# Rebalancing the last layer's tail across engines: centring and roots, output scale, and integer-tile evacuation

A Trainium2 kernel in raw Bass, reviewed for correctness before it was run.

## The reference

~~~python
import numpy as np
import jax
import jax.numpy as jnp
def _softmax(x, axis=-1):
    return jax.nn.softmax(x, axis=axis)
def _gelu(x):
    return jax.nn.gelu(x, approximate=True)
def _silu(x):
    return jax.nn.silu(x)
def _sigmoid(x):
    return jax.nn.sigmoid(x)
def _layernorm(x, axis=-1, eps=1e-05):
    m = jnp.mean(x, axis=axis, keepdims=True)
    v = jnp.var(x, axis=axis, keepdims=True)
    return (x - m) / jnp.sqrt(v + eps)
def _scatter_add(tgt, idx, src, axis=0):
    return tgt.at[idx].add(src)
def _segment_sum(src, seg, n):
    return jax.ops.segment_sum(src, seg, n)
kernel_name = 'mk_xattn_ffn_d2_seqx_r4_0a30f8'
def setup_inputs(seed: int=0):
    np.random.seed(seed)
    _w = jnp.asarray
    def _rec_inputs():
        import jax
        import jax.numpy as jnp
        _rk = jax.random.key(seed)
        x = -0.0002928 + 1 * jax.random.normal(jax.random.fold_in(_rk, 1), (16, 112, 256), jnp.float32)
        _lenS = 112 - jax.random.randint(jax.random.fold_in(_rk, 7), (16,), 0, max(1, 112 // 4) + 1, jnp.int32)
        _lenS2 = 375 - jax.random.randint(jax.random.fold_in(_rk, 8), (16,), 0, max(1, 375 // 4) + 1, jnp.int32)
        _ctx_1024P = jax.random.normal(jax.random.fold_in(_rk, 11), (16, 16, 256), jnp.float32)
        _ctx_1024c = jax.random.dirichlet(jax.random.fold_in(_rk, 511), 0.3 * jnp.ones((16,), jnp.float32), (16, 375))
        _ctx_1024t = jnp.einsum('bsk,bkd->bsd', _ctx_1024c, _ctx_1024P)
        _ctx_1024t = _ctx_1024t * jax.lax.rsqrt(jnp.mean(jnp.square(_ctx_1024t)) + 1e-12) * 0.953939
        ctx_1024 = -1.39393e-06 + 0.999914 * (_ctx_1024t + 0.3 * jax.random.normal(jax.random.fold_in(_rk, 611), (16, 375, 256), jnp.float32))
        _validS = jnp.arange(112)[None, :] < _lenS[:, None]
        _validS2 = jnp.arange(375)[None, :] < _lenS2[:, None]
        _causal = jnp.tril(jnp.ones((112, 112), dtype=bool))
        mask_BxS_bk1 = jnp.broadcast_to(_validS[:, :], (16, 112))
        return (x, ctx_1024, mask_BxS_bk1)
    x, ctx_1024, mask_BxS_bk1 = _rec_inputs()
    def _L0_xattn_setup():
        import jax, jax.numpy as jnp
        import numpy as np
        HEADS = 16
        DIM_HEAD = 64
        SCALE = DIM_HEAD ** (-0.5)
        key = jax.random.key(seed)
        ks = jax.random.split(key, 7)
        b, n, m, d = (2, 512, 512, 256)
        inner = HEADS * DIM_HEAD
        patch_embed = jax.random.normal(ks[0], (b, n, d), dtype=jnp.float32)
        pixel_embed = jax.random.normal(ks[1], (b, m, d), dtype=jnp.float32)
        s = 1.0 / np.sqrt(d)
        Wq = jax.random.normal(ks[2], (d, inner), dtype=jnp.float32) * s
        Wk = jax.random.normal(ks[3], (d, inner), dtype=jnp.float32) * s
        Wv = jax.random.normal(ks[4], (d, inner), dtype=jnp.float32) * s
        Wo = jax.random.normal(ks[5], (inner, d), dtype=jnp.float32) * (1.0 / np.sqrt(inner))
        bo = jax.random.normal(ks[6], (d,), dtype=jnp.float32) * 0.01
        return {'patch_embed': patch_embed, 'pixel_embed': pixel_embed, 'Wq': Wq, 'Wk': Wk, 'Wv': Wv, 'Wo': Wo, 'bo': bo}
    _L0_xattn_all = _L0_xattn_setup()
    _L0_xattn_in = {k: v for k, v in _L0_xattn_all.items() if k in ('Wq', 'Wk', 'Wv', 'Wo', 'bo')}
    del _L0_xattn_all
    def _L0_ffn_setup():
        import jax, jax.numpy as jnp
        import numpy as np
        D_MODEL = 256
        HIDDEN = 1024
        N_ROUTING = 2
        key = jax.random.key(seed)
        ks = jax.random.split(key, 10)
        s = 0.02
        x = jax.random.normal(ks[0], (4, 1024, D_MODEL), dtype=jnp.float32)
        gate_w = jax.random.normal(ks[1], (N_ROUTING, D_MODEL), dtype=jnp.float32) * s
        w1 = jax.random.normal(ks[2], (N_ROUTING, D_MODEL, HIDDEN), dtype=jnp.float32) * s
        b1 = jax.random.normal(ks[3], (N_ROUTING, HIDDEN), dtype=jnp.float32) * s
        w2 = jax.random.normal(ks[4], (N_ROUTING, HIDDEN, D_MODEL), dtype=jnp.float32) * s
        b2 = jax.random.normal(ks[5], (N_ROUTING, D_MODEL), dtype=jnp.float32) * s
        sw1 = jax.random.normal(ks[6], (D_MODEL, HIDDEN), dtype=jnp.float32) * s
        sb1 = jax.random.normal(ks[7], (HIDDEN,), dtype=jnp.float32) * s
        sw2 = jax.random.normal(ks[8], (HIDDEN, D_MODEL), dtype=jnp.float32) * s
        sb2 = jax.random.normal(ks[9], (D_MODEL,), dtype=jnp.float32) * s
        return {'x': x, 'gate_w': gate_w, 'w1': w1, 'b1': b1, 'w2': w2, 'b2': b2, 'sw1': sw1, 'sb1': sb1, 'sw2': sw2, 'sb2': sb2}
    _L0_ffn_all = _L0_ffn_setup()
    _L0_ffn_in = {k: v for k, v in _L0_ffn_all.items() if k in ('gate_w', 'w1', 'b1', 'w2', 'b2', 'sw1', 'sb1', 'sw2', 'sb2')}
    del _L0_ffn_all
    def _L1_xattn_setup():
        import jax, jax.numpy as jnp
        import numpy as np
        B, S, D = (16, 512, 256)
        NEG_BIG = 1000000000.0
        key0 = jax.random.key(seed)
        kq, kk, kv, km = jax.random.split(key0, 4)
        query = jax.random.normal(kq, (B, S, D), dtype=jnp.float32)
        key = jax.random.normal(kk, (B, S, D), dtype=jnp.float32)
        value = jax.random.normal(kv, (B, S, D), dtype=jnp.float32)
        mask = jax.random.randint(km, (B, S), 0, 2).astype(jnp.bool_)
        return {'query': query, 'key': key, 'value': value, 'mask': mask}
    _L1_xattn_all = _L1_xattn_setup()
    _L1_xattn_in = {k: v for k, v in _L1_xattn_all.items() if k in ()}
    del _L1_xattn_all
    def _L1_ffn_setup():
        import jax, jax.numpy as jnp
        import numpy as np
        EPS = 1e-05
        key = jax.random.key(seed)
        kx, kw, kb = jax.random.split(key, 3)
        B, S, K, N = (8, 2048, 256, 256)
        x = jax.random.normal(kx, (B, S, K), dtype=jnp.float32)
        W = jax.random.normal(kw, (N, K), dtype=jnp.float32) * 0.02
        weight_scale = jnp.maximum(jnp.max(jnp.abs(W), axis=1, keepdims=True) / 127.0, EPS)
        weight_int8 = jnp.clip(jnp.round(W / weight_scale), -128, 127).astype(jnp.int8)
        bias = jax.random.normal(kb, (N,), dtype=jnp.float32) * 0.01
        return {'x': x, 'weight_int8': weight_int8, 'weight_scale': weight_scale, 'bias': bias}
    _L1_ffn_all = _L1_ffn_setup()
    _L1_ffn_in = {k: v for k, v in _L1_ffn_all.items() if k in ('weight_int8', 'weight_scale', 'bias')}
    del _L1_ffn_all
    return {'x': x, 'ctx_1024': ctx_1024, 'mask_BxS_bk1': mask_BxS_bk1, 'L0_xattn_Wq': _L0_xattn_in['Wq'], 'L0_xattn_Wk': _L0_xattn_in['Wk'], 'L0_xattn_Wv': _L0_xattn_in['Wv'], 'L0_xattn_Wo': _L0_xattn_in['Wo'], 'L0_xattn_bo': _L0_xattn_in['bo'], 'L0_ffn_gate_w': _L0_ffn_in['gate_w'], 'L0_ffn_w1': _L0_ffn_in['w1'], 'L0_ffn_b1': _L0_ffn_in['b1'], 'L0_ffn_w2': _L0_ffn_in['w2'], 'L0_ffn_b2': _L0_ffn_in['b2'], 'L0_ffn_sw1': _L0_ffn_in['sw1'], 'L0_ffn_sb1': _L0_ffn_in['sb1'], 'L0_ffn_sw2': _L0_ffn_in['sw2'], 'L0_ffn_sb2': _L0_ffn_in['sb2'], 'L1_ffn_weight_int8': _L1_ffn_in['weight_int8'], 'L1_ffn_weight_scale': _L1_ffn_in['weight_scale'], 'L1_ffn_bias': _L1_ffn_in['bias']}
def reference(x, ctx_1024, mask_BxS_bk1, L0_xattn_Wq, L0_xattn_Wk, L0_xattn_Wv, L0_xattn_Wo, L0_xattn_bo, L0_ffn_gate_w, L0_ffn_w1, L0_ffn_b1, L0_ffn_w2, L0_ffn_b2, L0_ffn_sw1, L0_ffn_sb1, L0_ffn_sw2, L0_ffn_sb2, L1_ffn_weight_int8, L1_ffn_weight_scale, L1_ffn_bias):
    import jax
    import jax.numpy as jnp
    def _L0_xattn_ref(patch_embed, pixel_embed, Wq, Wk, Wv, Wo, bo):
        import jax, jax.numpy as jnp
        import numpy as np
        HEADS = 16
        DIM_HEAD = 64
        SCALE = DIM_HEAD ** (-0.5)
        b, n, _ = patch_embed.shape
        h, dh = (HEADS, DIM_HEAD)
        q = patch_embed @ Wq
        k = pixel_embed @ Wk
        v = pixel_embed @ Wv
        q = q.reshape(b, n, h, dh)
        k = k.reshape(b, -1, h, dh)
        v = v.reshape(b, -1, h, dh)
        sim = jnp.einsum('bihd,bjhd->bhij', q, k) * SCALE
        attn = jax.nn.softmax(sim, axis=-1)
        out = jnp.einsum('bhij,bjhd->bihd', attn, v)
        out = out.reshape(b, n, h * dh)
        return out @ Wo + bo
    def _L0_ffn_ref(x, gate_w, w1, b1, w2, b2, sw1, sb1, sw2, sb2):
        import jax, jax.numpy as jnp
        import numpy as np
        D_MODEL = 256
        HIDDEN = 1024
        N_ROUTING = 2
        B, S, D = x.shape
        xf = x.reshape(-1, D)
        gate_scores = xf @ gate_w.T
        gate_probs = jax.nn.softmax(gate_scores, axis=-1)
        top1 = jnp.argmax(gate_probs, axis=-1)
        one_hot = jax.nn.one_hot(top1, N_ROUTING, dtype=xf.dtype)
        masked = xf[None, :, :] * one_hot.T[:, :, None]
        h = jax.nn.relu(jnp.einsum('end,edh->enh', masked, w1) + b1[:, None, :])
        expert_out = jnp.einsum('enh,ehd->end', h, w2) + b2[:, None, :]
        routing_output = expert_out.sum(axis=0)
        shared = jax.nn.relu(xf @ sw1 + sb1) @ sw2 + sb2
        return (routing_output + shared).reshape(B, S, D)
    def _L1_xattn_ref(query, key, value, mask):
        import jax, jax.numpy as jnp
        import numpy as np
        B, S, D = (16, 512, 256)
        NEG_BIG = 1000000000.0
        d = query.shape[-1]
        scale = 1.0 / jnp.sqrt(jnp.asarray(d, dtype=query.dtype))
        e = jnp.einsum('bid,bjd->bij', query, key) * scale
        m = mask.astype(query.dtype)[:, :, None]
        e = e - (1.0 - m) * NEG_BIG
        a = jax.nn.softmax(e, axis=-1)
        return jnp.einsum('bij,bjd->bid', a, value)
    def _L1_ffn_ref(x, weight_int8, weight_scale, bias):
        import jax, jax.numpy as jnp
        import numpy as np
        EPS = 1e-05
        B, S, K = x.shape
        x2 = x.reshape(-1, K)
        x_scale = jnp.maximum(jnp.abs(x2).max() / 127.0, EPS)
        x_int8 = jnp.clip(jnp.round(x2 / x_scale), -128, 127).astype(jnp.int8)
        acc_i32 = jax.lax.dot_general(x_int8, weight_int8.T, dimension_numbers=(((1,), (0,)), ((), ())), preferred_element_type=jnp.int32)
        out = acc_i32.astype(jnp.float32) * x_scale * weight_scale.T
        out = out + bias
        return out.reshape(B, S, -1)
    x = x + _L0_xattn_ref(_layernorm(x, axis=-1), ctx_1024, L0_xattn_Wq, L0_xattn_Wk, L0_xattn_Wv, L0_xattn_Wo, L0_xattn_bo)
    x = x + _L0_ffn_ref(_layernorm(x, axis=-1), L0_ffn_gate_w, L0_ffn_w1, L0_ffn_b1, L0_ffn_w2, L0_ffn_b2, L0_ffn_sw1, L0_ffn_sb1, L0_ffn_sw2, L0_ffn_sb2)
    x = x + _L1_xattn_ref(_layernorm(x, axis=-1), ctx_1024, ctx_1024, mask_BxS_bk1)
    x = x + _L1_ffn_ref(_layernorm(x, axis=-1), L1_ffn_weight_int8, L1_ffn_weight_scale, L1_ffn_bias)
    return x
_drawn_inputs = setup_inputs
def setup_inputs(seed=0):
    import zlib
    import numpy as np
    out = dict(_drawn_inputs(seed))
    spreads = {}
    factors = {'L0_xattn_bo': 5.261,
     'L0_ffn_b1': 6.048,
     'L0_ffn_sb1': 7.82,
     'L0_ffn_sb2': 3.414,
     'L1_ffn_bias': 7.477}
    for name, (base, spread) in spreads.items():
        noise = np.random.default_rng([zlib.crc32(name.encode()), seed]).standard_normal(out[name].shape)
        drawn = base * np.exp(spread * noise) if base else spread * noise
        out[name] = jnp.asarray(drawn.astype(out[name].dtype))
    for name, factor in factors.items():
        out[name] = (out[name] * factor).astype(out[name].dtype)
    return out
~~~

## The kernel before

This version passed the check below.

Parts that the change does not touch are left out, as marked.

~~~python
from contextlib import ExitStack
import concourse.bass as bass
from concourse import mybir
F32 = mybir.dt.float32
F32R = mybir.dt.float32r
BF16 = mybir.dt.bfloat16
I8 = mybir.dt.int8
U8 = mybir.dt.uint8
I32 = mybir.dt.int32
ALU = mybir.AluOpType
ACT = mybir.ActivationFunctionType
AX = mybir.AxisListType
P = 128
LN_EPS = 1e-5
QUANT_EPS = 1e-5
NEG_BIG = 1e9
QMAX = 127.0
ROUND_MAGIC = 1.5 * 2.0 ** 23
RSQRT_MAGIC = float(0x5F3759DF)
NORM_OPS = 13
SEED_OPS = 4
POOL_ROOTS = 2
# ... lines 23 to 27 left out
def build_program(nc, x, ctx_t, ctx_n, row_mask, wq, wk, wv, wo, bo, gate, ffn_up, ffn_b1, ffn_down, ffn_b2,
                  w_int8, w_scale, q_bias, out):
    S, B, D = x.shape
    KT = D // P
    C = ctx_n.shape[1]
    CP = C + C % 2
    JT = 3
    CJ = C // JT
    INNER = wq.shape[2]
    DH = 64
    H = INNER // DH
    HH = H // 2
    PAIRS = HH // 2
    HID = ffn_up.shape[3]
    MT = HID // P
    SCALE = DH ** -0.5
    XSCALE = D ** -0.5
    assert JT * CJ == C and CJ <= P and S <= P and INNER == 2 * 512 and H * S <= 4 * 512
    GB = 4
    NG = B // GB
    GT = GB * S
    QUAD = 4
    SMALL_LOADS = 4
    SLOTS = NG + 1
    ROWS = SLOTS * GT
    SHARED_W, FIRST_W, SECOND_W = 0, 1, 2
    SEGMENTS = [("shared", 0), ("shared", 1), ("slot", 0), ("slot", SLOTS - 1)] + \
               [("slot", i) for i in range(1, SLOTS - 1)] + [("shared", 2), ("shared", 3)]
    assert NG == 4
    NS = len(SEGMENTS)
    SLOT_ORDER = [i for kind, i in SEGMENTS if kind == "slot"]
    FIRST_SLOT = [kind for kind, _ in SEGMENTS].index("slot")
    CHOSEN = SLOTS - 2
# ... lines 61 to 65 left out
    with ExitStack() as ctx:
        def sb(name, shape, dt=F32, stack=ctx):
            return stack.enter_context(nc.sbuf_tensor(name, shape, dt))
        def sem(name):
            return ctx.enter_context(nc.semaphore(name))
        bank = [ctx.enter_context(nc.psum_tensor(f"bank{i}", [P, 512], F32)) for i in range(8)]
# ... lines 72 to 191 left out
        CENTRED = 4
# ... lines 193 to 203 left out
        NR = len(ring)
# ... lines 205 to 210 left out
        routed = nc.dram_tensor("routed", (ROWS, D), F32, kind="Internal").ap()
        answers = nc.dram_tensor("answers", (ROWS, D), F32, kind="Internal").ap()
# ... lines 213 to 263 left out
        sum_ready = sem("sum_ready")
        scattered = sem("scattered")
        total_ready = sem("total_ready")
        which_step = sem("which_step")
        which_ready = sem("which_ready")
        idle_step = sem("idle_step")
        idle_ready = sem("idle_ready")
        b2_ready = sem("b2_ready")
        rows_loaded = [sem(f"rows_loaded{i}") for i in range(2)]
        rows_turned = sem("rows_turned")
        rows_hi = sem("rows_hi")
        y_rows_ready = sem("y_rows_ready")
        stored = [sem(f"stored{i}") for i in range(2)]
        gathered = [sem(f"gathered{i}") for i in range(2)]
        y_merged = sem("y_merged")
        norm3_ready = sem("norm3_ready")
        root_ready = sem("root_ready")
        centred_ready = sem("centred_ready")
        last_centred = sem("last_centred")
        root_step = sem("root_step")
        late_loaded = sem("late_loaded")
        xs_step = sem("xs_step")
        xs_ready = sem("xs_ready")
        up_ready = sem("up_ready")
        relu_ready = sem("relu_ready")
        hid_rounded = sem("hid_rounded")
        hid_ready = sem("hid_ready")
        down_ready = sem("down_ready")
        y_ready = sem("y_ready")
        y_turned = sem("y_turned")
        y_added = sem("y_added")
        ring_n_loaded = [sem(f"ring_n_loaded{i}") for i in range(9)]
        ring_t_loaded = [sem(f"ring_t_loaded{i}") for i in range(9)]
        energy_ready = sem("energy_ready")
        masked_ready = sem("masked_ready")
        neg_ready = sem("neg_ready")
        p2_ready = sem("p2_ready")
# ... lines 301 to 304 left out
        x2_added = sem("x2_added")
        scale_step = sem("scale_step")
        all_max = sem("all_max")
        out_scale_ready = sem("out_scale_ready")
        extreme_step = sem("extreme_step")
        mask_ready = sem("mask_ready")
        ratio_ready = sem("ratio_ready")
        clip_ready = sem("clip_ready")
        own_ratio_ready = sem("own_ratio_ready")
        clipped = sem("clipped")
        xi_turned = sem("xi_turned")
        xi_t_ready = sem("xi_t_ready")
        acc_ready = sem("acc_ready")
        abs_zeroed = sem("abs_zeroed")
        ident_b_ready = sem("ident_b_ready")
        out_t_ready = sem("out_t_ready")
# ... lines 321 to 324 left out
        PAIR_UNIT, Q_UNIT, K_UNIT, V_UNIT = -1, 0, 1, 5
        COUNT_COL = D
        Y_OUT = 1
# ... lines 328 to 335 left out
        MISC_BANK, IDLE_BANK = bank[7], bank[6]
# ... lines 337 to 342 left out
        GROUP_BANKS = (bank[3], bank[4])
# ... lines 344 to 387 left out
        SCORE_BANKS, HEADS_BANK, TURN_BANK, SUM_BANK, TOKENS_BANK = bank[2:6], bank[6], bank[7], bank[0], bank[1]
# ... lines 389 to 397 left out
        PIECES = []
# ... lines 399 to 404 left out
        FFN_PIECE = len(PIECES)
# ... lines 406 to 411 left out
        EXPERT_PIECE = FFN_PIECE + 2
        CHOSEN_PIECE = len(PIECES)
# ... lines 414 to 418 left out
        SPLIT_AT = {}
# ... lines 420 to 425 left out
        HALF_AT = {1: ("wq", 0), 2: ("wq", 1), 3: ("wo", 0), 4: ("wo", 1), 4 * B - 6: ("up", 0), 4 * B - 5: ("up", 1)}
# ... lines 427 to 446 left out
        VECTOR_RATIOS = (2, 2, 2, GB)
        @block.sync
        def _(eng):
# ... lines 450 to 454 left out
            def load_wq(c):
                half = slice(512 * c, 512 * c + 512)
                eng.dma_start(wq_sb[:, :, half], wq[:, :, half]).then_inc(wq_loaded[c], 16)
            eng.dma_start(x_all[:, 0:GB, :], x[:, 0:GB, :]).then_inc(x_loaded[0], 16)
            eng.wait_ge(consts, 1)
            eng.dma_start(ctx_raw[:, :, 0:C], ctx_t[0]).then_inc(ctx_loaded, 16)
# ... lines 461 to 467 left out
            load_piece(3)
            eng.dma_start(x_all[:, GB:B, :], x[:, GB:B, :]).then_inc(x_loaded[1], 16)
            eng.wait_ge(ctx_split, 1)
            eng.dma_start(ctx_raw[:, :, 0:C], ctx_t[1]).then_inc(ctx_loaded, 16)
# ... lines 472 to 495 left out
            load_piece(EXPERT_PIECE + 1)
            eng.dma_start(wi_words[:, :, :], w_int8).then_inc(late_loaded, 16)
            for dest, src in ((ws_col, w_scale), (qb_col, q_bias)):
                eng.dma_start(dest[:, :], src.rearrange("(k p) -> p k", p=P),
                              allow_slow_non_contiguous=True).then_inc(late_loaded, 16)
            load_piece(EXPERT_PIECE + 2)
            def load_rows(k):
# ... lines 503 to 558 left out
            for i in range(NG):
                for j in range(2):
                    eng.wait_ge(result_ready, 2 * i + j + 1)
                    b = GB * i + 2 * j
                    eng.dma_start(out[:, b:b + 2, :], result[i][:, 2 * D * j:2 * D * j + 2 * D]
                                  .rearrange("s (g d) -> s g d", g=2)).then_inc(out_stored, 16)
            eng.wait_ge(out_stored, 16 * 2 * NG)
        @block.gpsimd
        def _(eng):
# ... lines 568 to 576 left out
            eng.memset(xn[1], 0.0).then_inc(blank_ready, 1)
            eng.memset(abs_row[:, :], 0.0).then_inc(abs_zeroed, 1)
            eng.memset(eps_col[:, :], LN_EPS).then_inc(abs_zeroed, 1)
            eng.memset(ones_b[:, :], 1.0).then_inc(pool_step, 1)
            eng.memset(upto[:, :], 1.0).then_inc(pool_step, 1)
# ... lines 582 to 590 left out
            def add_bo(b):
                eng.wait_ge(xn_ready[0], b + 1)
                eng.tensor_tensor(x_all[:, b, :], x_all[:, b, :], bo_row[:, :], ALU.add).then_inc(bo_added, 1)
            def batch(b, last=False):
                for c, u in ((0, 2 * b), (1, 2 * b + 1)):
# ... lines 596 to 629 left out
            for h in range(2):
                eng.wait_ge(stored[h], 16 * SLOTS)
            for g in range(NG):
                gather(g)
            for g in range(POOL_ROOTS, NG):
                cols = slice(GB * g, GB * g + GB)
                half, term, rstd = (t[:, cols] for t in (norm3.half, norm3.term, norm3.rstd))
                base = 14 * (g - POOL_ROOTS)
                eng.wait_ge(norm3.step, (2 * GB + NORM_OPS) * POOL_ROOTS + (2 * GB + SEED_OPS) * (g - POOL_ROOTS + 1))
                for i in range(3):
                    if i:
                        eng.wait_ge(root_step, base + 4 * i)
                    eng.tensor_tensor(term, rstd, rstd, ALU.mult).then_inc(root_step, 1)
                    eng.wait_ge(root_step, base + 4 * i + 1)
                    eng.tensor_tensor(term, term, half, ALU.mult).then_inc(root_step, 1)
                    eng.wait_ge(root_step, base + 4 * i + 2)
                    eng.tensor_scalar(term, term, 1.5, None, ALU.add).then_inc(root_step, 1)
                    eng.wait_ge(root_step, base + 4 * i + 3)
                    eng.tensor_tensor(rstd, rstd, term, ALU.mult).then_inc(root_step, 1)
                eng.wait_ge(root_step, base + 12)
                eng.tensor_tensor(term, norm3.moments[:, cols, 0], rstd, ALU.mult).then_inc(root_step, 1)
                eng.wait_ge(root_step, base + 13)
                eng.tensor_scalar(shift3[:, cols], term, -1.0, None, ALU.mult).then_inc(root_step, 1)
            eng.wait_ge(scale_step, 2)
            eng.partition_all_reduce(abs_all[:, :], abs_row[:, :], P, bass.bass_isa.ReduceOp.max).then_inc(all_max, 1)
            eng.wait_ge(late_loaded, 16 * 3)
            eng.wait_ge(scale_step, 4)
            eng.tensor_scalar(out_scale[:, :], ws_col[:, :], x_scale[:, 0:1], None, ALU.mult) \
               .then_inc(out_scale_ready, 1)
        @block.scalar
        def _(eng):
            def piece_hi(i, h=None):
                _, hi, _, place = PIECES[i]
                if i < FFN_PIECE:
                    eng.wait_ge(half_loaded[i], 16)
                    eng.activation(hi, place, ACT.Copy).then_inc(weights_hi, 1)
                else:
                    eng.wait_ge(*piece_loaded(i))
                    for k in range(2) if h is None else (h,):
                        eng.activation(piece_half(hi, k), piece_half(place, k), ACT.Copy).then_inc(weights_hi, 1)
            def tokens_out(which, b, psum):
                eng.wait_ge(xn_turned[which], b + 1)
                eng.activation(xn_t[:, :, b, :], psum[:, 0:KT * S].rearrange("p (k s) -> p k s", k=KT), ACT.Copy) \
                   .then_inc(xn_t_ready[which], 1)
            def pair_out(t, e):
                eng.wait_ge(xn_turned[0], t + 1)
                eng.activation(xq_hi[:, :, e * S:(e + 1) * S], TOKENS_BANK[:, 0:KT * S]
# ... lines 677 to 822 left out
            def relu(s, m):
# ... lines 824 to 829 left out
                bias = hidden_bias(s, m)
                o = eng.activation(hid[n % 2][:, :], bank[(n + 1) % 3][:, 0:GT], ACT.Relu, bias=bias)
                if not is_slot(s):
                    o = eng.activation(hid_hi[n % 3][:, :], bank[(n + 1) % 3][:, 0:GT], ACT.Relu, bias=bias)
                o.then_inc(relu_ready, 1)
            eng.wait_ge(mask_ready, 1)
# ... lines 836 to 863 left out
            def soft(t):
                j = t % HH
                eng.wait_ge(neg_ready, t + 1)
                eng.activation(attn_p[t % 2], energy[t % 2], ACT.Exp, bias=neg_max[:, j:j + 1],
                               accum_out=row_sum[:, j:j + 1]).then_inc(p2_ready, 1)
            def attn_out(t):
                eng.wait_ge(p2_turned, t + 1)
                eng.activation(attn_t[t % 2][:, :, :], turned_bank(t)[0:CJ, 0:JT * S]
                               .rearrange("p (j s) -> p j s", j=JT), ACT.Copy).then_inc(p2_t_ready, 1)
            def centre(t):
                eng.wait_ge(norm4.step, 2 * t + 3 if t < B - 2 else 2 * t + 2)
                if t >= CENTRED:
                    eng.wait_ge(extreme_step, t - CENTRED + 1)
                eng.activation(centred[t % CENTRED], x_all[:, t, :], ACT.Identity, scale=-1.0,
                               bias=norm4.moments[:, t, 0:1]).then_inc(centred_ready, 1)
            masked(0)
            y_out(NS - 1)
            for t in range(B):
                if t >= 1:
                    attn_out(t - 1)
                soft(t)
                if t % GB == 2 and t // GB + 1 < NG:
                    group_out(t // GB + 1)
                if t + 1 < B:
                    masked(t + 1)
                if t % GB < 2 and t // GB + 1 < NG:
                    normalise_group(t // GB + 1, t % GB)
                if t >= 5:
                    centre(t - 5)
            attn_out(B - 1)
            for t in range(B - 5, B - 1):
                centre(t)
            eng.wait_ge(abs_zeroed, 2)
            for cols in (slice(0, B - 4), slice(B - 4, B)):
                eng.wait_ge(norm4.step, min(2 * cols.stop + 1, 2 * B))
                eng.activation(norm4.var[:, cols], norm4.moments[:, cols, 1], ACT.Sqrt, bias=eps_col[0:S, 0:1]) \
                   .then_inc(root_ready, 1)
            def ratios(i):
                if i >= 2:
                    eng.wait_ge(clip_ready, i - 1)
                for j in range(VECTOR_RATIOS[i], GB):
                    b = GB * i + j
                    o = eng.activation(ratio[i % 2][:, j * D:(j + 1) * D], x_all[:, b, :], ACT.Identity,
                                       scale=ratio_scale[:, b:b + 1], bias=ratio_shift[:, b:b + 1])
                o.then_inc(ratio_ready, 1)
            def xi_out(i):
                eng.wait_ge(xi_turned, i + 1)
                if i >= 2:
                    eng.wait_ge(acc_ready, KT * (i - 1))
                eng.activation(xi_t[i % 2][:, :, :], bank_b[i % 2][:, 0:KT * GT]
                               .rearrange("p (k t) -> p k t", k=KT), ACT.Copy).then_inc(xi_t_ready, 1)
            def answers_out(i):
                for part in (slice(0, GT),) if i < NG - 1 else (slice(0, 2 * S), slice(2 * S, GT)):
                    for k in range(KT):
                        eng.wait_ge(acc_ready, KT * i + k + 1)
                        eng.activation(out_t[i][:, k, part], bank[2 * (i % 2) + k][:, part], ACT.Identity,
                                       scale=out_scale[:, k:k + 1], bias=qb_col[:, k:k + 1]).then_inc(out_t_ready, 1)
            eng.wait_ge(scale_step, 7)
            ratios(0)
            ratios(1)
            ratios(2)
            xi_out(0)
            xi_out(1)
            eng.wait_ge(out_scale_ready, 1)
            eng.wait_ge(late_loaded, 16 * 3)
            answers_out(0)
            xi_out(2)
            answers_out(1)
            xi_out(NG - 1)
            answers_out(NG - 2)
            answers_out(NG - 1)
        @block.vector
        def _(eng):
            def piece_lo(i, h=None):
                _, hi, lo, place = PIECES[i]
                if i < FFN_PIECE:
                    eng.wait_ge(weights_hi, i + 1)
                    eng.tensor_tensor(lo, place, hi.bitcast(F32), ALU.subtract).then_inc(weights_split, 1)
                else:
                    for k in range(2) if h is None else (h,):
                        eng.wait_ge(weights_hi, hi_halves(i) + k + 1)
                        o = eng.tensor_tensor(piece_half(lo, k), piece_half(place, k), piece_half(hi, k).bitcast(F32),
                                              ALU.subtract)
                        if k == 1:
                            o.then_inc(weights_split, 1)
                        elif i == FFN_PIECE + 1:
                            o.then_inc(down_half, 1)
            def ctx_rest(b, e):
                eng.wait_ge(ctx_rounded, b + 1)
                eng.tensor_tensor(ctx_lo[e][:, :, :], ctx_raw[:, :, :], ctx_hi[e][:, :, :].bitcast(F32), ALU.subtract) \
                   .then_inc(ctx_split, 1)
            def norm_stats(norm, j, b):
                eng.bn_stats(norm.stats[:, j, :], x_all[:, b, :]).then_inc(norm.step, 1)
            def norm_moments(norm, j):
                eng.bn_aggr(norm.moments[:, j, :], norm.stats[:, j, :]).then_inc(norm.step, 1)
            def norm_op(norm, base, i, cols):
                var, half, term, bits, rstd = (t[:, cols] for t in (norm.var, norm.half, norm.term, norm.bits,
                                                                    norm.rstd))
                if i != 1:
                    eng.wait_ge(norm.step, base + i)
                if i == 0:
                    o = eng.tensor_scalar(var, norm.moments[:, cols, 1], LN_EPS, None, ALU.add)
                elif i == 1:
                    o = eng.tensor_scalar(half, norm.moments[:, cols, 1], LN_EPS, -0.5, ALU.add, ALU.mult)
                elif i == 2:
                    o = eng.tensor_scalar(bits, var.bitcast(I32), 1, None, ALU.arith_shift_right)
                elif i == 3:
                    o = eng.tensor_scalar(bits, bits, -1.0, RSQRT_MAGIC, ALU.mult, ALU.add)
                elif cols == slice(0, 1):
                    if i % 3 == 1:
                        o = eng.tensor_scalar(term, rstd, rstd, None, ALU.mult)
# ... lines 975 to 982 left out
                else:
                    o = eng.scalar_tensor_tensor(out=rstd, in0=term, scalar=1.5, in1=rstd, op0=ALU.add, op1=ALU.mult)
                o.then_inc(norm.step, 1)
            def norm_batches(norm, base, first, n):
                for b in range(first, first + n):
                    norm_stats(norm, b, b)
                eng.wait_ge(norm.step, base + n)
                for b in range(first, first + n):
                    norm_moments(norm, b)
                for i in range(NORM_OPS):
                    norm_op(norm, base + 2 * n, i, slice(first, first + n))
                eng.wait_ge(norm.step, base + 2 * n + NORM_OPS)
            def gate_choice(b, rows):
                eng.wait_ge(xn_ready[1], b + 1)
# ... lines 997 to 1021 left out
            def pair_rest(t, e):
                eng.wait_ge(xn_t_ready[0], t + 1)
                cols = slice(e * S, (e + 1) * S)
                eng.tensor_tensor(xq_lo[:, :, cols], TOKENS_BANK[:, 0:KT * S].rearrange("p (k s) -> p k s", k=KT),
                                  xq_hi[:, :, cols].bitcast(F32), ALU.subtract).then_inc(xq_split, 1)
            def unit_lo(f, k, cf, odd):
                eng.wait_ge(hi_ready, f.hi_count(k))
# ... lines 1029 to 1051 left out
            def heads_rest(u):
                eng.wait_ge(heads_t_ready, u + 1)
                eng.tensor_tensor(heads_lo[:, :, :],
                                  HEADS_BANK[:, 0:PAIRS * S].rearrange("p (a s) -> p a s", a=PAIRS),
                                  heads_hi[:, :, :].bitcast(F32), ALU.subtract).then_inc(heads_split, 1)
            def x_update(b, u, psum):
                eng.wait_ge(wo_ready, u + 1)
# ... lines 1059 to 1067 left out
            def batch(pair, odd, first=False, last=False):
# ... lines 1069 to 1071 left out
                for c, u, project, bf, units, later_units in halves(pair, odd, last):
                    steps = later_units.steps()
                    for v in range(2):
# ... lines 1075 to 1093 left out
                        if c == 1 and v == 0 and not first and not last:
                            norm_stats(norm2, 0, b - 1)
                            eng.wait_ge(norm2.step, (2 + NORM_OPS) * (b - 1) + 1)
                        pair_rcp(visit, v, 0)
                        if turning:
# ... lines 1099 to 1103 left out
                        if half and half[0] != "up":
                            raw, hi, lo, rounded, split = attention_weights(half[0])
                            eng.wait_ge(rounded, half[1] + 1)
                            eng.tensor_tensor(piece_half(lo, half[1]), piece_half(raw, half[1]),
                                              piece_half(hi, half[1]).bitcast(F32), ALU.subtract).then_inc(split, 1)
                        if v == 1 and c == 0 and not last:
                            ctx_rest(b + 1, 1 - odd)
# ... lines 1111 to 1124 left out
                        if c == 1 and v == 1 and not first and not last:
                            eng.wait_ge(norm2.step, (2 + NORM_OPS) * (b - 1) + 2 + NORM_OPS)
                            if second_batch:
                                eng.wait_ge(blanked, 16)
# ... lines 1129 to 1156 left out
            def norm1_steps(steps):
                base, rest = 2 * GB + 2 * NORM_OPS, B - GB
                for n in steps:
# ... lines 1160 to 1164 left out
                    elif n == 6:
                        eng.wait_ge(norm1.step, base + rest)
                        for b in range(GB, B):
                            norm_moments(norm1, b)
                    else:
                        for i in range(3 * (n - 7), min(3 * (n - 7) + 3, NORM_OPS)):
                            norm_op(norm1, base + 2 * rest, i, slice(GB, B))
                        if n == 11:
                            eng.wait_ge(norm1.step, base + 2 * rest + NORM_OPS)
            norm_batches(norm1, 2 + NORM_OPS, 1, GB - 1)
            opening = Units(0, 0)
# ... lines 1176 to 1188 left out
            batch(B - 2, 0)
            eng.tensor_scalar(mask_bias[:, :], mask_u8, 1.0, NEG_BIG, ALU.subtract, ALU.mult).then_inc(mask_ready, 1)
            batch(B - 2, 1, last=True)
            piece_lo(FFN_PIECE + 1, 0)
# ... lines 1193 to 1197 left out
            LAST = slice(B - 2, B)
            def finish_attention(n):
# ... lines 1200 to 1202 left out
                if n == 1:
                    x_update(B - 1, 2 * B - 1, MISC_BANK)
                    eng.wait_ge(x_added, 2 * B)
                    norm_stats(norm2, 1, B - 1)
                    eng.wait_ge(norm2.step, base + 2)
                    for j in range(2):
                        norm_moments(norm2, j)
# ... lines 1210 to 1212 left out
                if n == 3:
                    eng.wait_ge(norm2.step, base + 4 + NORM_OPS)
                    eng.wait_ge(scattered, 16 * (B - 2))
                    for j in range(2):
# ... lines 1217 to 1225 left out
                if n == 5:
# ... lines 1227 to 1230 left out
                    eng.tensor_tensor(idle_pair[:, :, :, 1], idle_hid[:, :, :], idle_pair[:, :, :, 0].bitcast(F32),
                                      ALU.subtract).then_inc(idle_step, 1)
                if n == 5:
                    eng.wait_ge(chosen_ready, B - 1)
# ... lines 1235 to 1297 left out
            def norm3_moments(g):
                eng.wait_ge(norm3.step, norm3_base(g) + GB)
                for b in range(GB * g, GB * g + GB):
                    norm_moments(norm3, b)
            def norm3_ops(g, start, stop):
# ... lines 1303 to 1305 left out
                if stop >= NORM_OPS:
                    eng.wait_ge(norm3.step, norm3_base(g + 1))
                    eng.scalar_tensor_tensor(out=shift3[:, cols], in0=norm3.moments[:, cols, 0], scalar=-1.0,
                                             in1=norm3.rstd[:, cols], op0=ALU.mult, op1=ALU.mult) \
                       .then_inc(norm3_ready, 1)
            for s in range(NS):
                for m in range(MT):
# ... lines 1313 to 1317 left out
                    eng.tensor_tensor(hid_lo[n % 3][:, :], hid[n % 2][:, :], hid_hi[n % 3][:, :].bitcast(F32),
                                      ALU.subtract).then_inc(hid_ready, 1)
                    if s == 0:
                        finish_attention(m)
# ... lines 1322 to 1354 left out
                            norm3_ops(1, 0, NORM_OPS)
            def largest(t):
                eng.wait_ge(masked_ready, t + 1)
                j = t % HH
                eng.tensor_reduce(neg_max[:, j:j + 1], energy[t % 2], AX.X, ALU.max, negate=True) \
                   .then_inc(neg_ready, 1)
            def rcp2(t):
                eng.wait_ge(p2_ready, t + 1)
                j = t % HH
                eng.reciprocal(row_rcp[:, j:j + 1], row_sum[:, j:j + 1]).then_inc(rcp2_ready, 1)
            def update(t):
                eng.wait_ge(mix_ready, t + 1)
                eng.wait_ge(rcp2_ready, t + 1)
                j = t % HH
                eng.scalar_tensor_tensor(out=x_all[:, t, :], in0=mixed_bank(t)[0:S, 0:D],
                                         scalar=row_rcp[:, j:j + 1], in1=x_all[:, t, :],
                                         op0=ALU.mult, op1=ALU.add).then_inc(x2_added, 1)
            def largest_rest(t):
                if t < B - 1:
                    eng.wait_ge(centred_ready, t + 1)
                eng.tensor_reduce(extreme[:, t:t + 1], centred[t % CENTRED], AX.X, ALU.max, apply_absolute_value=True) \
                   .then_inc(extreme_step, 1)
            def last_moments(t):
                eng.wait_ge(norm4.step, max(2 * t, 1) if t < B - 1 else 2 * t + 1)
                norm_moments(norm4, t)
            def last_stats(t):
                norm_stats(norm4, t, t)
            largest(0)
            for t in range(B + 2):
                if t + 1 < B:
                    largest(t + 1)
                if t >= B:
                    eng.wait_ge(x2_added, t - 2)
                    last_stats(t - 3)
                    last_moments(t - 4)
                if t >= 2:
                    update(t - 2)
                if 1 <= t < B + 1:
# ... lines 1393 to 1406 left out
                if t == 2:
                    eng.wait_ge(late_loaded, 16 * 3)
                    eng.wait_ge(down_ready, NS)
                    eng.tensor_copy(wi[:, :, :].rearrange("p k n -> p (k n)"), wi_raw).then_inc(scale_step, 1)
                if t == 0:
                    norm3_merge(2)
                    norm3_stats(2)
                if t == 1:
                    norm3_moments(2)
                    norm3_ops(2, 0, SEED_OPS)
                if t == 3:
                    norm3_merge(3)
                if t == 4:
                    norm3_stats(3)
                if t == 5:
                    norm3_moments(3)
                    norm3_ops(3, 0, SEED_OPS)
            eng.wait_ge(x2_added, B)
            norm_stats(norm4, B - 1, B - 1)
            last_moments(B - 1)
            eng.wait_ge(extreme_step, B - CENTRED)
            eng.wait_ge(norm4.step, 2 * B)
            eng.tensor_scalar(centred[(B - 1) % CENTRED], x_all[:, B - 1, :], norm4.moments[:, B - 1, 0:1], None,
                              ALU.subtract).then_inc(last_centred, 1)
            largest_rest(B - 3)
            largest_rest(B - 2)
            eng.wait_ge(last_centred, 1)
            largest_rest(B - 1)
            eng.wait_ge(root_ready, 2)
            eng.reciprocal(norm4.rstd, norm4.var[:, :]).then_inc(norm4.step, 1)
            eng.wait_ge(norm4.step, 2 * B + 1)
            eng.wait_ge(extreme_step, B)
            eng.tensor_tensor(extreme[:, :], extreme[:, :], norm4.rstd[:, :], ALU.mult).then_inc(extreme_step, 1)
            eng.wait_ge(extreme_step, B + 1)
            eng.wait_ge(abs_zeroed, 2)
            eng.tensor_reduce(abs_row[0:S, :], extreme[:, :], AX.X, ALU.max).then_inc(scale_step, 1)
            eng.scalar_tensor_tensor(out=mean_rstd[:, :], in0=norm4.moments[:, :, 0], scalar=-1.0,
                                     in1=norm4.rstd[:, :], op0=ALU.mult, op1=ALU.mult).then_inc(scale_step, 1)
            eng.wait_ge(all_max, 1)
            eng.tensor_scalar(x_scale[:, :], abs_all[:, :], 1.0 / QMAX, QUANT_EPS, ALU.mult, ALU.max) \
               .then_inc(scale_step, 1)
            eng.wait_ge(scale_step, 4)
            eng.reciprocal(x_scale_rcp[:, :], x_scale[:, :]).then_inc(scale_step, 1)
            eng.wait_ge(scale_step, 5)
            for dest, per_token in ((ratio_scale, norm4.rstd), (ratio_shift, mean_rstd[:, :])):
                eng.tensor_scalar(dest[:, :], per_token, x_scale_rcp[0:S, 0:1], None, ALU.mult) \
                   .then_inc(scale_step, 1)
            def own_ratios(i):
                if i >= 2:
                    eng.wait_ge(clip_ready, i - 1)
                for j in range(VECTOR_RATIOS[i]):
                    b = GB * i + j
                    eng.tensor_scalar(ratio[i % 2][:, j * D:(j + 1) * D], x_all[:, b, :],
                                      norm4.moments[:, b, 0:1], ratio_scale[:, b:b + 1],
                                      ALU.subtract, ALU.mult).then_inc(own_ratio_ready, 1)
            def quantise(i):
                if VECTOR_RATIOS[i] < GB:
# ... lines 1464 to 1466 left out
                   .then_inc(clipped, 1)
                eng.wait_ge(clipped, i + 1)
                if i >= 3:
                    eng.wait_ge(xi_turned, i - 2)
                eng.tensor_scalar(xi[i % 3][:, :, :].rearrange("s g d -> s (g d)"), ratio[i % 2][:, :],
                                  ROUND_MAGIC, ROUND_MAGIC, ALU.add, ALU.subtract).then_inc(clip_ready, 1)
            def add_answers(i):
                for h in range(2):
                    b = GB * i + 2 * h
                    eng.wait_ge(out_turned, 2 * i + h + 1)
                    eng.tensor_tensor(result[i][:, 2 * D * h:2 * D * h + 2 * D].rearrange("s (b d) -> s b d", b=2),
                                      x_all[:, b:b + 2, :], bank[4 + h][0:S, :].rearrange("s (b d) -> s b d", b=2),
                                      ALU.add).then_inc(result_ready, 1)
            eng.wait_ge(scale_step, 6)
            own_ratios(0)
            own_ratios(1)
            for i in range(NG):
                quantise(i)
                if i + 2 < NG:
                    own_ratios(i + 2)
            for i in range(NG):
                add_answers(i)
        @block.tensor
        def _(eng):
            def turn_tokens(which, b, psum, rows=None):
                eng.wait_ge(xn_ready[which], b + 1)
                rows = xn[which] if rows is None else rows
                for k in range(KT):
                    t = eng.transpose(psum[:, k * S:(k + 1) * S], rows[:, k * P:(k + 1) * P], ident[0:S, 0:S])
                t.then_inc(xn_turned[which], 1)
            def count_chosen(b, psum):
                eng.wait_ge(chosen_ready, b + 1)
                if positive(b):
                    eng.wait_ge(sum_ready, b)
                col = psum[0:S, COUNT_COL:COUNT_COL + 1]
                eng.matmul(col, upto[:, :], chosen[:, 0:1], start=True, stop=False)
                eng.matmul(col, ones_b[:, 0:S], chosen_sum[:, 0:1], start=False, stop=True).then_inc(counted, 1)
            def unit(f, k, cf, bf, e):
                if positive(f.count(k) - 1):
# ... lines 1506 to 1548 left out
            def quad_scores(visit, units, c, v, odd):
                for k in (K_UNIT + 2 * v, K_UNIT + 2 * v + 1):
                    eng.wait_ge(proj_used[k % 2], units.count(k))
                if positive(visit):
                    eng.wait_ge(exp_ready, QUAD * visit)
                heads = [slice(DH * e, DH * e + DH) for e in range(2)]
                for p in range(2):
                    for i, (a, b) in enumerate(split_products(((0, 1), (0, 1)))):
# ... lines 1557 to 1776 left out
            def turn_group(g):
                if g >= 1:
                    eng.wait_ge(y_added, 2 * NG)
                    eng.wait_ge(xn_t_ready[2], 2 * g)
                for i in range(2):
# ... lines 1782 to 1890 left out
            def turn_integers(i):
# ... lines 1892 to 1894 left out
                if i >= 2:
                    eng.wait_ge(xi_t_ready, i - 1)
                for a in range(KT * GB):
                    k, j = divmod(a, GB)
                    m = eng.transpose(bank_b[i % 2][:, a * S:(a + 1) * S], xi[i % 3][:, j, k * P:(k + 1) * P],
                                      ident_b[0:S, 0:S])
                m.then_inc(xi_turned, 1)
            def products(i):
                eng.wait_ge(xi_t_ready, i + 1)
                if i == 0:
                    eng.wait_ge(scale_step, 1)
                for n in range(KT):
                    if i >= 2:
                        eng.wait_ge(out_t_ready, KT * (i - 2) + n + 1)
                    for k in range(KT):
                        m = eng.matmul(bank[2 * (i % 2) + n][:, 0:GT], wi[:, k, n * P:(n + 1) * P],
                                       xi_t[i % 2][:, k, :], start=(k == 0), stop=(k == KT - 1))
                    m.then_inc(acc_ready, 1)
            def turn_answers(i):
                for h in range(2):
                    eng.wait_ge(out_t_ready, KT * (i + 1) if i < NG - 1 else KT * (i + 1 + h))
                    if i >= 1:
                        eng.wait_ge(result_ready, 2 * (i - 1) + h + 1)
# ... lines 1918 to 1936 left out
def kernel(**inputs):
# ... lines 1938 to 1971 left out
    for name, a in laid.items():
        a = np.ascontiguousarray(a)
        arrays[f"in_{name}"] = a
        args.append(nc.dram_tensor(f"in_{name}", a.shape, mb.dt.from_np(a.dtype), kind="ExternalInput").ap())
    s, b, d = laid["x"].shape
    args.append(nc.dram_tensor("out_0", (s, b, d), mb.dt.float32, kind="ExternalOutput").ap())
# ... lines 1978 to 1981 left out
~~~

## The change

The change evens out the work at the end of the last quantised layer. ScalarE now centres every batch, including the final one, and takes the first group of square roots before the last four centrings. The per-channel output scale moves from GpSimd to VectorE, next to the values it needs. VectorE also evacuates the last group of transposed integers, so ScalarE can go straight from one group of answers to the next.

~~~diff
--- before.py
+++ after.py
@@ -278,9 +278,8 @@
         y_merged = sem("y_merged")
         norm3_ready = sem("norm3_ready")
         root_ready = sem("root_ready")
         centred_ready = sem("centred_ready")
-        last_centred = sem("last_centred")
         root_step = sem("root_step")
         late_loaded = sem("late_loaded")
         xs_step = sem("xs_step")
         xs_ready = sem("xs_ready")
@@ -651,12 +650,8 @@
                 eng.wait_ge(root_step, base + 13)
                 eng.tensor_scalar(shift3[:, cols], term, -1.0, None, ALU.mult).then_inc(root_step, 1)
             eng.wait_ge(scale_step, 2)
             eng.partition_all_reduce(abs_all[:, :], abs_row[:, :], P, bass.bass_isa.ReduceOp.max).then_inc(all_max, 1)
-            eng.wait_ge(late_loaded, 16 * 3)
-            eng.wait_ge(scale_step, 4)
-            eng.tensor_scalar(out_scale[:, :], ws_col[:, :], x_scale[:, 0:1], None, ALU.mult) \
-               .then_inc(out_scale_ready, 1)
         @block.scalar
         def _(eng):
             def piece_hi(i, h=None):
                 _, hi, _, place = PIECES[i]
@@ -889,16 +884,19 @@
                 if t % GB < 2 and t // GB + 1 < NG:
                     normalise_group(t // GB + 1, t % GB)
                 if t >= 5:
                     centre(t - 5)
-            attn_out(B - 1)
-            for t in range(B - 5, B - 1):
-                centre(t)
-            eng.wait_ge(abs_zeroed, 2)
-            for cols in (slice(0, B - 4), slice(B - 4, B)):
+            def last_root(cols):
                 eng.wait_ge(norm4.step, min(2 * cols.stop + 1, 2 * B))
                 eng.activation(norm4.var[:, cols], norm4.moments[:, cols, 1], ACT.Sqrt, bias=eps_col[0:S, 0:1]) \
                    .then_inc(root_ready, 1)
+            attn_out(B - 1)
+            centre(B - 5)
+            eng.wait_ge(abs_zeroed, 2)
+            last_root(slice(0, B - 4))
+            for t in range(B - 4, B):
+                centre(t)
+            last_root(slice(B - 4, B))
             def ratios(i):
                 if i >= 2:
                     eng.wait_ge(clip_ready, i - 1)
                 for j in range(VECTOR_RATIOS[i], GB):
@@ -928,9 +926,8 @@
             eng.wait_ge(late_loaded, 16 * 3)
             answers_out(0)
             xi_out(2)
             answers_out(1)
-            xi_out(NG - 1)
             answers_out(NG - 2)
             answers_out(NG - 1)
         @block.vector
         def _(eng):
@@ -1369,10 +1366,9 @@
                 eng.scalar_tensor_tensor(out=x_all[:, t, :], in0=mixed_bank(t)[0:S, 0:D],
                                          scalar=row_rcp[:, j:j + 1], in1=x_all[:, t, :],
                                          op0=ALU.mult, op1=ALU.add).then_inc(x2_added, 1)
             def largest_rest(t):
-                if t < B - 1:
-                    eng.wait_ge(centred_ready, t + 1)
+                eng.wait_ge(centred_ready, t + 1)
                 eng.tensor_reduce(extreme[:, t:t + 1], centred[t % CENTRED], AX.X, ALU.max, apply_absolute_value=True) \
                    .then_inc(extreme_step, 1)
             def last_moments(t):
                 eng.wait_ge(norm4.step, max(2 * t, 1) if t < B - 1 else 2 * t + 1)
@@ -1423,15 +1419,10 @@
                     norm3_ops(3, 0, SEED_OPS)
             eng.wait_ge(x2_added, B)
             norm_stats(norm4, B - 1, B - 1)
             last_moments(B - 1)
-            eng.wait_ge(extreme_step, B - CENTRED)
-            eng.wait_ge(norm4.step, 2 * B)
-            eng.tensor_scalar(centred[(B - 1) % CENTRED], x_all[:, B - 1, :], norm4.moments[:, B - 1, 0:1], None,
-                              ALU.subtract).then_inc(last_centred, 1)
             largest_rest(B - 3)
             largest_rest(B - 2)
-            eng.wait_ge(last_centred, 1)
             largest_rest(B - 1)
             eng.wait_ge(root_ready, 2)
             eng.reciprocal(norm4.rstd, norm4.var[:, :]).then_inc(norm4.step, 1)
             eng.wait_ge(norm4.step, 2 * B + 1)
@@ -1481,11 +1472,19 @@
             own_ratios(0)
             own_ratios(1)
             for i in range(NG):
                 quantise(i)
+                if i == 1:
+                    eng.tensor_scalar(out_scale[:, :], ws_col[:, :], x_scale[:, 0:1], None, ALU.mult) \
+                       .then_inc(out_scale_ready, 1)
                 if i + 2 < NG:
                     own_ratios(i + 2)
-            for i in range(NG):
+            add_answers(0)
+            eng.wait_ge(xi_turned, NG)
+            eng.wait_ge(acc_ready, KT * (NG - 2))
+            eng.tensor_copy(xi_t[(NG - 1) % 2][:, :, :], bank_b[(NG - 1) % 2][:, 0:KT * GT]
+                            .rearrange("p (k t) -> p k t", k=KT)).then_inc(xi_t_ready, 1)
+            for i in range(1, NG):
                 add_answers(i)
         @block.tensor
         def _(eng):
             def turn_tokens(which, b, psum, rows=None):
~~~

## The check

The check is the build for the chip, then a run in the instruction-level simulator with its race detector on. The run must end, and the outputs must be finite and agree with the reference within bounds. The ways it can end:

A. it passes
B. a data race: two accesses to the same memory (SBUF, PSUM or DRAM) that nothing orders, a PSUM bank conflict among them
C. a semaphore race: a wait that different increments can meet, or an increment or clear that is not ordered with a wait and can change what the wait sees
D. deadlock or hang: instructions wait on each other for ever, whether the build finds the cycle, the simulator stops, or the run times out
E. NaN or inf turns up in an output or on the way
F. wrong values: finite, but they differ from the reference by more than the check allows
G. a read of memory that was never written or still holds another tile's data, or an access out of bounds
H. the build refuses the kernel: no space, an operand or instruction that the hardware rules do not allow, or a check of the builder such as low-precision accumulation
I. the chip stops the program with an error

## The review, before the run

**Most doubtful: `xi_t_ready` now has two producers.** Before, ScalarE made all four increments in the order 0, 1, 2, 3. Now it makes three (`xi_out(0)`, `xi_out(1)`, `xi_out(2)`) and VectorE makes the one for group 3. The total is still 4, so `products(3)`, which waits for 4, needs them all.

`products(2)` waits for `xi_t_ready` 3. It means "groups 0, 1 and 2 are in SBUF", but groups 0, 1 and 3 also add up to 3. The question is whether VectorE's increment can come before `xi_out(2)`'s. VectorE's copy is gated by three things:
- `add_answers(0)`, which needs `out_turned` 2. That needs `turn_answers(0)`, which needs `out_t_ready` 2, which is `answers_out(0)`. ScalarE runs that before `xi_out(2)`.
- `eng.wait_ge(xi_turned, NG)`, which needs `turn_integers(3)`. That waits only for `xi_t_ready` 2 on this semaphore.
- `eng.wait_ge(acc_ready, KT * (NG - 2))`, which is 4, so `products(1)`.

None of these names `xi_out(2)`. The only remaining protection is TensorE program order. If `products(2)` is issued before `turn_integers(3)` or before `turn_answers(0)`, its wait comes before VectorE's increment.

The final TensorE order is not shown. The usual order for two `bank_b` and two `xi_t` buffers is products 0, integers 2, products 1, integers 3, answers 0, products 2. There, both gates open before `products(2)` waits, so `xi_out(2)` and VectorE's copy are unordered. The count of 3 can then be met without group 2, and `products(2)` would read `xi_t[0]` too early.

Typical timing would hide this, because ScalarE starts `xi_out(2)` while VectorE is still in `add_answers(0)`. A detector that works from ordering would still object. Nearby code keeps separate semaphores for the two engines (`ratio_ready` and `own_ratio_ready`), and the old code did the same with `last_centred`.

**Data of the moved copy.** `xi_t[1]` was last read by `products(1)`, closed by `acc_ready` 4. `bank_b[1]` was last read by `xi_out(1)`, closed through `turn_integers(3)`. VectorE may read 2-byte PSUM elements. Safe.

**Centring.** The pattern of the waits implies that `norm4.step` reaches 2t+3 after moments t, then 30 after moments 14, 31 after stats 15 and 32 after moments 15. `centre(15)` waits for 32. It also waits for `extreme_step` 12, so batch 11 has left `centred[3]`. `centred_ready` reaches 16 and `largest_rest(15)` waits for 16. Only ScalarE increments it. Negating the centred value does not alter the absolute maximum.

**Roots.** `last_root(slice(0, 12))` waits for 25, which is moments 11. The second call waits for 32. `root_ready` reaches 2 before the reciprocal. The reciprocal raises `norm4.step` to 33 only after `centre(15)`. The VectorE wait for `norm4.step` 32 that was removed is covered by `root_ready` 2 and `norm4.step` 33.

**Deadlock.** `centre(12)` now follows a root that needs step 25, lower than the 27 it needs itself. Stats 15 and moments 15 are issued before `largest_rest(13)`. No cycle is visible. The copy needs `turn_answers(0)` ahead of `products(3)` on TensorE, which is likely.

**Output scale.** VectorE waited for `late_loaded` 48 at t == 2, and for `scale_step` 4 after writing `x_scale`. `out_scale_ready` gets its one increment after `quantise(1)`. Nothing VectorE needs up to that point depends on `answers_out(0)`. Safe.

**Build, numerics, uninitialised reads.** Shapes and dtypes match the earlier forms. No new buffer appears. The arithmetic is the same apart from the engine. Nothing doubtful.

The least trusted place is `.then_inc(xi_t_ready, 1)` on VectorE's copy, set against `products(2)`.

Chances: A 27%, B 6%, C 58%, D 4%, E 0.5%, F 2%, G 1%, H 1%, I 0.5%.

Forecast: C

## The result

The version failed with a semaphore race.

~~~text
SemaphoreRace: DVE (I-3992) increments semaphore 240:xi_t_ready from 3 to 4 and is not ordered after PE (I-8185)'s wait for it >= 3, which can be met by Activation (I-2031) (incremented it to 3) and also by this update: on hardware the wait may pass after either.
~~~

## The repair

A later version passed the same check. Against the failing version:

~~~diff
--- before.py
+++ after.py
@@ -307,18 +307,19 @@
         out_scale_ready = sem("out_scale_ready")
         extreme_step = sem("extreme_step")
         mask_ready = sem("mask_ready")
         ratio_ready = sem("ratio_ready")
         clip_ready = sem("clip_ready")
         own_ratio_ready = sem("own_ratio_ready")
         clipped = sem("clipped")
         xi_turned = sem("xi_turned")
         xi_t_ready = sem("xi_t_ready")
+        last_xi_ready = sem("last_xi_ready")
         acc_ready = sem("acc_ready")
         abs_zeroed = sem("abs_zeroed")
         ident_b_ready = sem("ident_b_ready")
         out_t_ready = sem("out_t_ready")
         out_turned = sem("out_turned")
         result_ready = sem("result_ready")
         out_stored = sem("out_stored")
         block = ctx.enter_context(nc.Block())
         PAIR_UNIT, Q_UNIT, K_UNIT, V_UNIT = -1, 0, 1, 5
@@ -1476,19 +1477,19 @@
                 if i == 1:
                     eng.tensor_scalar(out_scale[:, :], ws_col[:, :], x_scale[:, 0:1], None, ALU.mult) \
                        .then_inc(out_scale_ready, 1)
                 if i + 2 < NG:
                     own_ratios(i + 2)
             add_answers(0)
             eng.wait_ge(xi_turned, NG)
             eng.wait_ge(acc_ready, KT * (NG - 2))
             eng.tensor_copy(xi_t[(NG - 1) % 2][:, :, :], bank_b[(NG - 1) % 2][:, 0:KT * GT]
-                            .rearrange("p (k t) -> p k t", k=KT)).then_inc(xi_t_ready, 1)
+                            .rearrange("p (k t) -> p k t", k=KT)).then_inc(last_xi_ready, 1)
             for i in range(1, NG):
                 add_answers(i)
         @block.tensor
         def _(eng):
             def turn_tokens(which, b, psum, rows=None):
                 eng.wait_ge(xn_ready[which], b + 1)
                 rows = xn[which] if rows is None else rows
                 for k in range(KT):
                     t = eng.transpose(psum[:, k * S:(k + 1) * S], rows[:, k * P:(k + 1) * P], ident[0:S, 0:S])
@@ -1893,19 +1894,22 @@
                 eng.wait_ge(clip_ready, i + 1)
                 if i >= 2:
                     eng.wait_ge(xi_t_ready, i - 1)
                 for a in range(KT * GB):
                     k, j = divmod(a, GB)
                     m = eng.transpose(bank_b[i % 2][:, a * S:(a + 1) * S], xi[i % 3][:, j, k * P:(k + 1) * P],
                                       ident_b[0:S, 0:S])
                 m.then_inc(xi_turned, 1)
             def products(i):
-                eng.wait_ge(xi_t_ready, i + 1)
+                if i < NG - 1:
+                    eng.wait_ge(xi_t_ready, i + 1)
+                else:
+                    eng.wait_ge(last_xi_ready, 1)
                 if i == 0:
                     eng.wait_ge(scale_step, 1)
                 for n in range(KT):
                     if i >= 2:
                         eng.wait_ge(out_t_ready, KT * (i - 2) + n + 1)
                     for k in range(KT):
                         m = eng.matmul(bank[2 * (i % 2) + n][:, 0:GT], wi[:, k, n * P:(n + 1) * P],
                                        xi_t[i % 2][:, k, :], start=(k == 0), stop=(k == KT - 1))
                     m.then_inc(acc_ready, 1)
~~~

## Which parts matter

Each of these was run through the same check:

- only the part of the repair at lines 316 to 316 (from `acc_ready = sem("acc_ready")`) of the failing version: failed with a semaphore race, as before
- the repair without its part at lines 1485 to 1485 (from `.rearrange("p (k t) -> p k t", k=KT)).then_inc(xi_t_ready, 1)`) of the failing version: failed with a semaphore race, as before
- the repair without its part at lines 1902 to 1902 (from `eng.wait_ge(xi_t_ready, i + 1)`) of the failing version: deadlocked ("DeadlockException: Deadlock detected! / simulate(): machine quiescent with 13 timeline(s) still parked — deadlock: /   core 0 I-2041: parked on SemWait { wait: SyncWait { sync_type: semaphore, id: 242, ant_name: Some("acc_ready"), wait_mode: sem_ge_imm, wait_value: Some(7), wait_reg: None }, receive_overhead_ns: 8 }")

## Why

The fault lies in the new last line of the evacuation on VectorE, `.rearrange("p (k t) -> p k t", k=KT)).then_inc(xi_t_ready, 1)`, together with the deletion of `xi_out(NG - 1)` on ScalarE. Before the change ScalarE made all four increments of `xi_t_ready` in program order, so a count of n meant that groups 0 to n-1 were in SBUF. After it ScalarE makes three, for groups 0, 1 and 2, and VectorE makes the one for group 3.

In `products(i)`, `eng.wait_ge(xi_t_ready, i + 1)` asks for 3 at i = 2. The waits in `turn_integers` ask for at most 2 (`i - 1` at i = 3), so the message's "wait for it >= 3" is the one in `products(2)`. Groups 0, 1, 2 add up to 3, and so do groups 0, 1, 3.

VectorE's copy is held by `add_answers(0)`, `eng.wait_ge(xi_turned, NG)` and `eng.wait_ge(acc_ready, KT * (NG - 2))`, which is 4 with KT = 2. On ScalarE, `answers_out(0)` stands before `xi_out(2)`, so none of these requires `xi_out(2)` to have run. None requires `products(2)` to have passed its wait either.

A bad order follows. ScalarE finishes `answers_out(0)` and is slow in `xi_out(2)`. VectorE finishes `add_answers(0)`, copies group 3 into `xi_t[1]` and raises the count from 2 to 3. `products(2)` then passes while `xi_t[0]` does not yet hold all of group 2.

In the run shown the order was the intended one. Activation raised the count to 3 and DVE raised it from 3 to 4. The tool objects because the DVE update could have met the same wait.

TensorE's final order is left out. The message implies that nothing VectorE's copy waits for stands after `products(2)`'s wait on TensorE; otherwise the increment would be ordered after that wait.

The repair gives group 3 its own semaphore. Two lines do the work:
- VectorE's copy now increments `last_xi_ready`.
- `products(NG - 1)` waits for `last_xi_ready` 1.

`xi_t_ready` is again raised by ScalarE alone, so 3 means that `xi_out(2)` has completed. This is a cure and not only silence for the checker, because the ambiguous count no longer exists.

The partial runs agree:
- The declaration `last_xi_ready = sem("last_xi_ready")` alone failed as before. It is needed only so that the other two lines can name the semaphore.
- Without the changed increment the race came back as before, although `products(NG - 1)` no longer used `xi_t_ready`. The shared increment is therefore the cause, and the wait at 4 is not.
- Without the changed wait the run deadlocked. TensorE reaches `products(3)` and waits for `xi_t_ready` 4, but only ScalarE's three increments remain. ScalarE reaches `answers_out(3)` after its last `xi_out`, and its first wait is `acc_ready` 2*3 + 0 + 1 = 7, which only `products(3)` can raise. That is the printed `wait_value: Some(7)`.

The moved centring, the split roots and the output scale on VectorE have nothing to do with the fault. The repair leaves them as they are and passes.

The evidence does not settle how close in time VectorE's copy and `xi_out(2)` run, nor whether the bad order ever happens.

## On a chip

It could do harm: if VectorE's copy finishes before ScalarE's `xi_out(2)`, `products(2)` can read `xi_t[0]` while it still holds group 0's integers in whole or in part, and group 2's answers would then come out wrong with no error. This rests on the code's waits and on the Trainium skill's "Trainium Architecture — The Big Picture", which says that the engines run in parallel and synchronise only through semaphores. Nothing shown measures whether the timing on a chip would ever produce that order.

## The review in hindsight

The review named the fault and the right letter. The deciding step was to ask what each value of the semaphore means once two engines raise it: "groups 0, 1 and 3 also add up to 3". It then went through all three gates on VectorE's copy and found that "None of these names `xi_out(2)`".

It saw that TensorE's program order was the only protection left, and it said plainly that this order is not shown. The order it supposed, with integers 3 and answers 0 ahead of products 2, agrees with what the message implies.

It also expected ordinary timing to hide the fault: "A detector that works from ordering would still object." The message bears this out, since Activation did raise the count to 3 first. Its pointer to `ratio_ready` and `own_ratio_ready`, one semaphore for each engine, is the pattern that the repair follows. The parts it closed as safe are unchanged in the passing version. There is no real flaw to name.

## What to carry to other kernels

When one trip of a loop moves to another engine, look at the semaphore that the trip used to raise. A correct total is not enough: for every wait below the total, check that no other subset of the producers can reach that count. If another subset can, because the new producer is not ordered after such a wait, one cure is to give it its own semaphore, and then to change the increment and the matching wait together: here, leaving the old increment kept the race, and leaving the old wait deadlocked. The Trainium skill's "DMA: Bandwidth & Descriptors" reports the same kind of miscount on trn2 for two DMAs in flight that share one semaphore, gone once each buffer had its own.
